# A change to a kernel

A Trainium2 kernel in raw Bass. Each change is traced through the code before it is run; then its result is given, and at the end why.

## The inputs

From the reference program:

~~~python
kernel_name = 'mk_adaln_attn_ffn_d1_seqx_r4_74dc9a'
~~~

The reference program's inputs, by name, type and shape:

~~~text
x: float32 [64, 64, 256]
itok_B_0_15: int32 [64]
itok_B_0_3: int32 [64]
L0_cond_weight: float32 [16, 256, 256]
L0_cond_bias: float32 [16, 256]
L0_attn_Wq: float32 [256, 256]
L0_attn_bq: float32 [256]
L0_attn_Aq: float32 [8, 256]
L0_attn_Bq: float32 [256, 8]
L0_attn_Wk: float32 [256, 256]
L0_attn_bk: float32 [256]
L0_attn_Ak: float32 [8, 256]
L0_attn_Bk: float32 [256, 8]
L0_attn_Wv: float32 [256, 256]
L0_attn_bv: float32 [256]
L0_attn_Av: float32 [8, 256]
L0_attn_Bv: float32 [256, 8]
L0_attn_Wo: float32 [256, 256]
L0_attn_bo: float32 [256]
L0_attn_Ao: float32 [8, 256]
L0_attn_Bo: float32 [256, 8]
L0_attn_rezero: float32 [1]
L0_cond2_lora_A: float32 [4, 16, 256]
L0_cond2_lora_B: float32 [4, 256, 16]
L0_cond2_lang_embed: float32 [4, 256]
L0_ffn_Ws1: float32 [256, 1024]
L0_ffn_bs1: float32 [1024]
L0_ffn_Ws2: float32 [512, 256]
L0_ffn_bs2: float32 [256]
L0_ffn_We1: float32 [12, 256, 1536]
L0_ffn_be1: float32 [12, 1536]
L0_ffn_We2: float32 [12, 768, 256]
L0_ffn_be2: float32 [12, 256]
L0_ffn_Wr: float32 [256, 12]
L0_ffn_br: float32 [12]
~~~

## The kernel

This version passes the check below. Parts that the changes do not touch are left out, as marked.

~~~python
import numpy as np
import concourse.bass as bass
from concourse import mybir
from contextlib import ExitStack
P = 128
B, S, D = 64, 64, 256
H, HD = 16, 16
NCAT, NLANG, RANK, LR = 16, 4, 16, 8
NE, HR, HS = 12, 768, 512
TAU = 1.5
TOK = B * S
NT = TOK // P
KC = D // P
U = 2 * P
# ... lines 15 to 20 left out
NS = (2 * TOK + NE * (P - 1)) // P
NJ, NJS = HR // 2 // P, HS // 2 // P
CW = 2 * P
UNITS = NE * NJ + NJS
HH = NJ * P
E2 = HR // P * D
SCRATCH = 14240
PAIRS, TB = 2 * NT, 4
BATCHES = PAIRS // TB
PAD_ROW = 2 * TOK
RING = 6
YR = 3
# ... lines 33 to 39 left out
def adaln_attn_moe(nc, args, out):
    f32, bf16, i32, u32 = mybir.dt.float32, mybir.dt.bfloat16, mybir.dt.int32, mybir.dt.uint32
    ALU, ACT, AX = mybir.AluOpType, mybir.ActivationFunctionType, mybir.AxisListType
    ds = bass.ds
# ... lines 44 to 46 left out
    with ctx:
        def sb(name, shape, dt=f32):
            return ctx.enter_context(nc.sbuf_tensor(name, shape, dt))
        def sem(name):
            return ctx.enter_context(nc.semaphore(name))
# ... lines 52 to 54 left out
        col, at = {}, 0
# ... lines 56 to 58 left out
        ident = col["ident"]
        w1m = sb("w1_merged", [P, UNITS * CW])
        w1b = sb("w1_bias", [P, UNITS * P], bf16)
# ... lines 62 to 76 left out
        expert_of = sb("expert_of", [1, NS], i32)
# ... lines 78 to 80 left out
        ws2 = sb("ws2", [P, HS // P, D])
# ... lines 82 to 84 left out
        x2res = arena[:, SCRATCH:]
# ... lines 86 to 153 left out
        r_et = cut(NS, NE)
        r_cmp = r_et.rearrange("p t e -> p (t e)")[:, 0:NE * NT].rearrange("p (e t) -> p e t", e=NE)
        r_ef = cut(NS)
# ... lines 157 to 161 left out
        l_ps = cut(NJ * P)
        l_be1 = cut(NJ * P)
        l_rest = cut(NJ * P)
        l_high = cut(NJ * P // 2).bitcast(bf16)
        l_mid = cut(NJ * P // 2).bitcast(bf16)
        lg_parts = cut(NT // 2, NLANG, NE)
        inv_T = cut(D)
        stage_w = [stage[:, j * 1024:(j + 1) * 1024].rearrange("p (c r n) -> p c r n", c=KC, r=4) for j in range(NJ)]
# ... lines 170 to 175 stand in the diff
        s_rowT = [cut(P) for _ in range(2)]
        s_wide = [cut(2 * P) for _ in range(2)]
        s_langT = [cut(P).bitcast(bf16) for _ in range(2)]
        cut = Cut(ltT)
        w1x = [cut(NJ * CW) for _ in range(2)]
        w1bx = [cut(NJ * P // 2) for _ in range(2)]
        gated_be2 = [cut(D) for _ in range(2)]
        cut = Cut(stage)
# ... lines 184 to 191 stand in the diff
        s_ones = sem("s_ones")
        d_x = [sem(f"d_x{s}") for s in range(2)]
        d_cw = [sem(f"d_cw{s}") for s in range(2)]
        d_cb = [sem(f"d_cb{s}") for s in range(2)]
        d_be1, d_ws2 = sem("d_be1"), sem("d_ws2")
        s_const, s_hot, s_sp1, s_sp1c, s_mrg, s_mrgc, r_lang_ok, ar_ps, ar_sb = [sem(n) for n in (
            "s_const", "s_hot", "s_sp1", "s_sp1c", "s_mrg", "s_mrgc", "r_lang_ok", "ar_ps", "ar_sb")]
        l_sum, l_cut = sem("l_sum"), sem("l_cut")
        s_first, s_values = sem("s_first"), sem("s_values")
        s_zero, s_row_rest, s_pad = sem("s_zero"), sem("s_row_rest"), sem("s_pad")
        chain = sem("chain")
        (c_ps, c_ok, cT_ps, cT_sb, xbo_sb, xres_sb, q_ps, q_sb, k_ps, v_ps, k_sb, v_sb, s_ps, max_sb, shift_sb,
         prob_sb, pT_ps, pTa_sb, pTv_sb, o_ps, rsum_sb, inv_sb, wide_sb, invT_ps, invT_sb, o_sb, att_ps, x2_sb, x2T_ps, x2T_sb,
         t_ps, t_sb, tT_ps, tT_sb, lg_sb, kept_t, kept_x2) = [sem(n) for n in (
# ... lines 206 to 208 left out
        d_stage = [sem(f"d_stage{j}") for j in range(NJ)]
        d_w2, d_be2, d_gated, gate_col = sem("d_w2"), sem("d_be2"), sem("d_gated"), sem("gate_col")
        tile_hot, ids_hot, ids_ps, ids_sb = sem("tile_hot"), sem("ids_hot"), sem("ids_ps"), sem("ids_sb")
        merge_ps, merge_sb, pair_bias, r_gap, r_exp, r_chosen, r_rank, r_slots, r_gates, r_done = [sem(n) for n in (
            "merge_ps", "merge_sb", "pair_bias", "r_gap", "r_exp", "r_chosen", "r_rank", "r_slots", "r_gates", "r_done")]
# ... lines 214 to 221 stand in the diff
        near_loads = [(bo_bc, a["bo_rows"]), (bv_half, a["bv_half"])]
        rest_loads = [
            (ba[:, :, :].rearrange("p c n -> p (c n)"), a["lora_ba"]), (consts[:, EARLY:], a["consts"][:, EARLY:]),
            (lang_i[:, :], a["lang_of"]), (lang_b[:, :], a["lang_rows"]),
            (a_rows, a["lora_a"]), (aT.rearrange("p c l n -> p (c l n)"), a["lora_aT"])]
# ... lines 227 to 233 left out
        def copy_first(engine, copy, t, s, j):
            e = engine.value_load(expert_of[0:1, ds(t, 1)], min_val=0, max_val=NE - 1)
            copy(w1x[s % 2][:, j * CW:(j + 1) * CW], w1m[:, ds(e * (NJ * CW) + j * CW, CW)]).then_inc(w1x_ok[j], 1)
# ... lines 237 to 239 left out
        def _(sp):
# ... lines 241 to 243 left out
            def first_of(e, j):
                return a["we1"][ds(e, 1), j, :, :].rearrange("o p n -> (o p) n")
            def load_x(i, s):
                sp.dma_start(x_in[s], a["x_both"][ds(i, 1), :, :].rearrange("o p n -> (o p) n")).then_inc(d_x[s], 16)
            def load_condition(i, s):
                cats = [sp.value_load(cat_i[0:1, ds(i * 2 + b, 1)], min_val=0, max_val=NCAT - 1) for b in range(2)]
                for b, cat in enumerate(cats):
                    sp.dma_start(cond_w[s][:, b].rearrange("p c n -> p (c n)"), a["cond_w"][ds(cat, 1), :, :].rearrange(
                        "o p n -> (o p) n")).then_inc(d_cw[s], 16)
                for b, cat in enumerate(cats):
                    sp.dma_start(cond_bias[s][b * S:(b + 1) * S, :], a["L0_cond_bias"][ds(cat, 1), :].rearrange(
# ... lines 255 to 261 left out
            def load_be1(g):
                sp.dma_start(l_be1, a["be1_rows"][ds(g, 1), :, :].rearrange("o p n -> (o p) n")).then_inc(d_be1, 16)
# ... lines 264 to 283 left out
            sp.dma_start(ws2[:, :, :].rearrange("p k n -> p (k n)"), a["ws2"]).then_inc(d_ws2, 16)
# ... lines 285 to 310 left out
            def store_out(n, d_out):
                sp.wait_ge(comb_ok, n + 1)
                sp.dma_start(out_rows[ds(n * P, P), :], x2res[:, ds(n * D, D)]).then_inc(d_out, 16)
# ... lines 314 to 332 left out
        def _(pool):
# ... lines 334 to 338 left out
            def residual(i, odd):
# ... lines 340 to 345 left out
                nc.gpsimd.tensor_tensor(x_res[s], x_in[s][:, 0:D], bo_rz, ALU.add).then_inc(xbo_sb, 1)
            def residual_c(i, odd):
# ... lines 348 to 350 left out
                nc.gpsimd.tensor_tensor(x_res[s], x_res[s], c_sb, ALU.add).then_inc(xres_sb, 1)
            def keep(i, odd):
                pool.wait_ge(x2_sb, i + 1)
                nc.gpsimd.tensor_tensor(x2res[:, ds(i * D, D)], x2[int(odd)], bs2_bc[:, :], ALU.add).then_inc(kept_x2, 1)
# ... lines 355 to 358 left out
            def cut_bias(g, units, dst):
# ... lines 360 to 362 left out
                if not isinstance(g, int) or g > 0:
                    pool.wait_ge(l_cut, 4 * g)
                nc.gpsimd.tensor_tensor(l_rest[:, 0:n], l_ps[:, 0:n], l_be1[:, 0:n], ALU.add).then_inc(l_sum, 1)
                pool.wait_ge(l_sum, g + 1)
                nc.gpsimd.tensor_tensor(l_high[:, 0:n], l_rest[:, 0:n], col["past_high"].to_broadcast([P, n]),
                                        ALU.mult).then_inc(l_cut, 1)
                pool.wait_ge(l_cut, 4 * g + 1)
                nc.gpsimd.tensor_tensor(l_rest[:, 0:n], l_rest[:, 0:n], l_high[:, 0:n], ALU.subtract).then_inc(l_cut, 1)
                pool.wait_ge(l_cut, 4 * g + 2)
                nc.gpsimd.tensor_tensor(l_mid[:, 0:n], l_rest[:, 0:n], col["past_mid"].to_broadcast([P, n]),
                                        ALU.mult).then_inc(l_cut, 1)
                pool.wait_ge(l_cut, 4 * g + 3)
                nc.gpsimd.tensor_tensor(dst, l_rest[:, 0:n], l_mid[:, 0:n], ALU.subtract).then_inc(l_cut, 1)
# ... lines 376 to 387 left out
            pool.dma_start(out_rows[TOK:TOK + P, :], zero_out).then_inc(d_dummy, 16)
# ... lines 389 to 398 left out
            cut_bias(0, NJS, w1b[:, NE * NJ * P:])
            with pool.Fori(0, NE) as e:
                tile_steps(2 * e + 3, True)
                tile_steps(2 * e + 4, False)
                cut_bias(e + 1, NJ, w1b[:, ds(e * (NJ * P), NJ * P)])
# ... lines 404 to 411 left out
            for k in range(2):
# ... lines 413 to 415 left out
                pool.dma_start(gated_rows[k * TOK:(k + 1) * TOK, :].rearrange("(t p) n -> p t n", p=P),
                               lrows[:, :, :]).then_inc(d_gated, 16)
                pool.wait_ge(d_gated, 16 * k + 16)
            def load_rows(t, s):
                pool.indirect_dma_start(s_row[s], None, gated_rows,
                                        bass.IndirectOffsetOnAxis(from_row[:, t:t + 1], 0)).then_inc(d_row[s], 16)
            def add_rows(t, s):
                pool.wait_ge(y_ok, t + 1)
                if t > 0:
                    pool.wait_ge(d_add, 16 * t)
                pool.wait_ge(d_dummy, 16)
                pool.indirect_dma_start(out_rows,
                                        bass.IndirectOffsetOnAxis(to_row[:, t:t + 1], 0),
# ... lines 429 to 436 stand in the diff
                load_rows(s, s)
            pool.wait_ge(r_done, 1)
            pool.wait_ge(shx_ok, TOK // U)
            pool.wait_ge(l_cut, 4 * (NE + 1))
            for t in range(2):
# ... lines 442 to 456 stand in the diff
            copy = nc.scalar.copy
            for n in range(4):
                act.dma_start(low[32 * n:32 * n + LR, :], a["low"][n]).then_inc(d_low, 16)
            act.dma_start(consts[:, 0:EARLY], a["consts"][:, 0:EARLY]).then_inc(d_first, 16)
            act.dma_start(small, a["small"]).then_inc(d_first, 16)
# ... lines 462 to 466 left out
            def merge_copy(n, j, at_col):
                act.wait_ge(merge_ps, n + 1)
                copy(w1m[:, ds(at_col, CW)], ps[:, 6, 0:CW])
                copy(l_ps[:, j * P:(j + 1) * P], ps[:, 6, CW:CW + P]).then_inc(merge_sb, 1)
            def pair_bias_copy(e):
                act.wait_ge(merge_ps, 2 * e + 3)
                act.wait_ge(l_sum, e + 1)
                copy(l_ps[:, 0:2 * P], ps[:, 7, D:D + 2 * P]).then_inc(pair_bias, 1)
            def pair_copy(e):
                copy(w1m[:, ds(e * (NJ * CW), 2 * CW)], ps[:, 6, 0:2 * CW]).then_inc(merge_sb, 1)
            def cT_copy(i):
                act.wait_ge(cT_ps, i + 1)
                copy(cT, ps[:, 5, 0:D].rearrange("p (c n) -> p c n", c=KC)).then_inc(cT_sb, 1)
# ... lines 480 to 485 left out
            def exps(i):
                for half in range(2):
                    act.wait_ge(shift_sb, 2 * i + (half + 1))
                    part = probs[:, 512 * half:512 * half + 512]
                    nc.scalar.activation(part, part, ACT.Exp).then_inc(prob_sb, 1)
            def pT_copy(i):
                act.wait_ge(pT_ps, 2 * i + 1)
                copy(probsT[:, 0:4, :].rearrange("p a n -> p (a n)"), ps[:, 0, :]).then_inc(pTa_sb, 1)
# ... lines 494 to 502 left out
            def invT_copy(i):
# ... lines 504 to 506 left out
                copy(inv_T, ps[:, 7, D:2 * D]).then_inc(invT_sb, 1)
            def x2T_copy(i):
                act.wait_ge(x2T_ps, i + 1)
                copy(x2T, ps[:, 7, 0:D].rearrange("p (c n) -> p c n", c=KC)).then_inc(x2T_sb, 1)
            def tT_copy(i):
                act.wait_ge(tT_ps, i + 1)
                copy(ltT[:, ds(i * P, P)], ps[:, 6, 0:P]).then_inc(tT_sb, 1)
            def routers_copy():
                act.wait_ge(s_sp1, 1)
                copy(wr[0:NLR + NLANG, :], ps[0:NLR + NLANG, 6, 0:NE]).then_inc(s_sp1c, 1)
# ... lines 517 to 540 left out
            for j in range(NJS):
                tile_steps(1 + j, merged=dict(n=j, j=j, at_col=(NE * NJ + j) * CW))
            with act.Fori(0, NE) as e:
# ... lines 544 to 546 left out
                tile_steps(i + 1, pair_of=e, merged=dict(n=2 * e + 3, j=2, at_col=e * (NJ * CW) + 2 * CW))
            for i in range(2 * NE + 3, NT):
                tile_steps(i)
            def unit_copy(u, half):
                copy(sh_x[:, half, :], ltT[:, ds(u * U, U)])
                copy(sh_lang[:, half, :, :], langB[:, :, ds(u * (U // S), U // S)]).then_inc(shx_ok, 1)
# ... lines 553 to 568 left out
            with act.Fori(1, TOK // U // 2 - 1) as w:
# ... lines 570 to 572 left out
            def widen(t, s, arrived):
                act.wait_ge(d_row[s], arrived)
                if not isinstance(t, int) or t > 1:
                    act.wait_ge(rowT_ps, t - 1)
                copy(s_wide[s % 2][:, 0:P].rearrange("p (d n) -> p d n", d=2),
# ... lines 578 to 608 stand in the diff
            def link(ins):
                links[0] += 1
                ins.then_inc(chain, 1)
                dve.wait_ge(chain, links[0])
            V = nc.vector
            def low_rank_weight(at, n):
                dve.wait_ge(s_mrg, at + 1)
                dve.wait_ge(d_wT[n], 16)
                flat = wm[n].rearrange("p c n -> p (c n)")
                ins = V.scalar_tensor_tensor(out=flat, in0=ps[:, 7 if n == 3 else n, :], scalar=1.0 / LR, in1=flat,
                                             op0=ALU.mult, op1=ALU.add)
                if n < 3:
                    ins.then_inc(s_mrgc, 1)
                else:
                    link(ins)
                    V.tensor_scalar(flat, flat, rz, None, ALU.mult).then_inc(s_mrgc, 1)
            def c_add(i, odd):
# ... lines 626 to 630 left out
                V.tensor_tensor(c_sb, ps[:, 5, 0:D], cond_bias[s], ALU.add).then_inc(c_ok, 1)
            def k_spread(i):
                dve.wait_ge(k_ps, i + 1)
                for m in range(KC):
                    last = V.scalar_tensor_tensor(
                        out=kD[:, m], in0=ps[:, 4, m * P:(m + 1) * P].unsqueeze(1).to_broadcast([P, 2, P]),
                        scalar=bk_col[:, m:m + 1], in1=col["kmask"].unsqueeze(2).to_broadcast([P, 2, P]),
                        op0=ALU.add, op1=ALU.mult)
                last.then_inc(k_sb, 1)
            def v_spread(i, odd):
                dve.wait_ge(v_ps, i + 1)
                for h in range(2):
                    r = slice(h * S, (h + 1) * S)
                    last = V.tensor_tensor(
# ... lines 645 to 647 left out
                        ALU.add)
                last.then_inc(v_sb, 1)
            scores = ps[:, 0:4, 0:256].rearrange("p g (h k) -> p g h k", k=S)
            def shift(i):
# ... lines 652 to 655 left out
                for half in range(2):
# ... lines 657 to 659 left out
                    dve.wait_ge(max_sb, 2 * i + (half + 1))
# ... lines 661 to 668 left out
            def sums(i):
# ... lines 670 to 672 left out
                V.tensor_reduce(rsum, probs.rearrange("p (a k) -> p a k", k=S), AX.X, ALU.add).then_inc(rsum_sb, 1)
# ... lines 674 to 678 left out
            def normalize(i):
# ... lines 680 to 683 left out
                V.tensor_tensor(oT.rearrange("p c n -> p (c n)"), ps[:, 7, 0:D], inv_T, ALU.mult).then_inc(o_sb, 1)
            def x2_add(i, odd):
# ... lines 686 to 690 left out
                V.tensor_tensor(x2[s], ps[:, 7, 0:D], x_res[s], ALU.add).then_inc(x2_sb, 1)
            def lang_routers():
                dve.wait_ge(s_sp1c, 1)
                V.tensor_tensor(r_lang[0:TW, :].rearrange("p (l n) -> p l n", l=NLANG),
                                wr[0:TW, :].unsqueeze(1).to_broadcast([TW, NLANG, NE]),
                                col["block"][0:TW, :].rearrange("p (l n) -> p l n", l=NLANG),
                                ALU.mult).then_inc(r_lang_ok, 1)
            def router_consts():
# ... lines 699 to 702 left out
                V.tensor_scalar(e_bc.rearrange("p l n -> p (l n)"),
                                ps[:, 6, KC * NLANG * NE:(KC + 1) * NLANG * NE], 1.0 / TAU, None,
                                ALU.mult).then_inc(ar_sb, 1)
# ... lines 706 to 711 left out
            def t_mask(i):
# ... lines 713 to 720 left out
                V.tensor_tensor(trow, t_all[:, :, 0:RANK].unsqueeze(1).to_broadcast([P, 2, NLANG, RANK]),
                                hot.unsqueeze(1).unsqueeze(3).to_broadcast([P, 2, NLANG, RANK]), ALU.mult).then_inc(t_sb, 1)
            def logit_sum(i):
                dve.wait_ge(t_sb, i + 1)
                V.tensor_reduce(logits[:, ds(i, 1), :].rearrange("p o n -> p (o n)"),
                                lrow.rearrange("p l n -> p n l"), AX.X, ALU.add).then_inc(lg_sb, 1)
# ... lines 727 to 760 left out
            V.tensor_scalar(bq_quarter, bq_col, 0.25, None, ALU.mult).then_inc(s_first, 1)
# ... lines 762 to 765 left out
            V.tensor_scalar(bo_rz, bo_bc, rz, None, ALU.mult).then_inc(s_first, 1)
# ... lines 767 to 773 left out
                V.tensor_scalar(langB[:, hf, :], lang_tmp, col["half"][:, hf:hf + 1], None, ALU.mult)
# ... lines 775 to 794 left out
            def chosen_experts():
                V.tensor_tensor(chosen.rearrange("p (t e) -> p t e", e=NE), r_m1, r_m2, ALU.add).then_inc(r_chosen, 1)
# ... lines 797 to 821 left out
            def hot_ids(q):
                at = ds(q * TB, TB)
# ... lines 824 to 829 left out
            def hot_batch(q, buf):
                at = hot_ids(q)
# ... lines 832 to 836 left out
                V.tensor_tensor(hot_id[buf][:, :, :, :],
                                hot_tile[:, :, :].unsqueeze(2).to_broadcast([P, TB, 2, NS]),
                                id_parts[:, at, :].unsqueeze(3).to_broadcast([P, TB, 2, NS]),
                                ALU.mult).then_inc(ids_hot, 1)
            def row_numbers():
# ... lines 842 to 848 left out
                V.tensor_tensor(to_row[:, :], u, v, ALU.add).then_inc(ids_sb, 1)
            def gates():
# ... lines 851 to 853 left out
                V.tensor_tensor(gate[:, 1, :], gate[:, 0, :], r_d, ALU.mult).then_inc(r_gates, 1)
            def tile_experts():
# ... lines 856 to 858 left out
                V.tensor_scalar(expert_of[:, :], r_ef[0:1, :], -1.0, None, ALU.add).then_inc(r_done, 1)
            def sh_multiply(u, half):
                for hf in range(2):
                    dve.wait_ge(shg_ok, 2 * u + (hf + 1))
                    V.tensor_tensor(sh_aT[half][:, 2 * hf:2 * hf + 2, :].rearrange("p k n -> p (k n)"), ps[:, hf, :],
                                    sh_g[hf], ALU.mult).then_inc(sha_ok, 1)
            def combine(u, v, half):
                n = 2 * u + v
                dve.wait_ge(shy_ps, n + 1)
                V.tensor_tensor(x2res[:, ds(n * D, D)], x2res[:, ds(n * D, D)], ps[:, 4 + v, half * D:(half + 1) * D],
                                ALU.add).then_inc(comb_ok, 1)
# ... lines 870 to 880 left out
            dve.wait_ge(l_cut, 4 * (NE + 1))
# ... lines 882 to 887 left out
            for v in range(2):
                combine(0, v, 0)
# ... lines 890 to 892 left out
            for v in range(2):
                combine(1, v, 1)
# ... lines 895 to 897 left out
            for v in range(2):
                combine(2, v, 0)
# ... lines 900 to 902 left out
            for v in range(2):
                combine(3, v, 1)
            def shared_two(w, last=False, batch=None):
# ... lines 906 to 910 left out
                for v in range(2):
                    combine(2 * w, v, 0)
# ... lines 913 to 918 left out
                for v in range(2):
                    combine(2 * w + 1, v, 1)
            shared_two(2, batch=0)
            with dve.Fori(3, 2 + BATCHES // 4) as w:
                shared_two(w, batch=4 * w - 8)
            row_numbers()
# ... lines 925 to 943 stand in the diff
                    dve.wait_ge(y_ok, t - 1)
# ... lines 945 to 985 stand in the diff
            def warm(n):
                for _ in range(n):
                    mm(ps[:, 6, 0:P], ones_b[:, :], ones_b[:, :], start=True, stop=True)
            def router_rows():
                pe.wait_ge(d_rest, REST)
                for c in range(KC):
                    last = mm(ps[0:NLR + NLANG, 6, 0:NE], ba[:, c, 0:NLR + NLANG], wr_raw[:, c, :], start=(c == 0),
                              stop=(c == KC - 1))
                last.then_inc(s_sp1, 1)
            def low_rank_products():
                pe.wait_ge(d_low, 16 * 4)
                for k in range(KC):
                    for n in PROJECTIONS:
                        r = slice(32 * n, 32 * n + LR)
                        last = mm(ps[:, 7 if n == 3 else n, k * D:(k + 1) * D], low[r, k * P:(k + 1) * P], low[r, D:2 * D],
# ... lines 1001 to 1003 left out
            def router_products():
                pe.wait_ge(r_lang_ok, 1)
                n = NLANG * NE
                for c in range(KC):
                    mm(ps[:, 6, c * n:(c + 1) * n], a_rows[:, c * P:(c + 1) * P], r_lang[0:NLR, :], start=True, stop=True)
                mm(ps[:, 6, KC * n:(KC + 1) * n], ones_f[NLR:TW, :], r_lang[NLR:TW, :], start=True,
                   stop=True).then_inc(ar_ps, 1)
            def condition(i, odd):
# ... lines 1012 to 1016 left out
                for b in range(2):
                    for k in range(KC):
                        last = mm(ps[b * S:(b + 1) * S, 5, 0:D], xT[s][:, k, b * S:(b + 1) * S],
                                  cond_w[s][:, b, k, :], start=(k == 0), stop=(k == KC - 1))
                last.then_inc(c_ps, 1)
            def c_transpose(i):
                pe.wait_ge(c_ok, i + 1)
                for c in range(KC):
                    last = tr(ps[:, 5, c * P:(c + 1) * P], c_sb[:, c * P:(c + 1) * P], ident)
# ... lines 1026 to 1111 left out
            def row_transpose(i):
                pe.wait_ge(t_sb, i + 1)
                tr(ps[:, 6, 0:P], trow.rearrange("p d l r -> p (d l r)"), ident).then_inc(tT_ps, 1)
# ... lines 1115 to 1207 left out
            with pe.Fori(0, NE) as e:
# ... lines 1209 to 1213 left out
            def hidden(u, half, hf):
                if hf == 0:
                    pe.wait_ge(shx_ok, u + 1)
                if not (isinstance(u, int) and u == 0):
                    pe.wait_ge(sha_ok, 2 * u + (hf - 1))
                for j in range(NJS):
                    unit = NE * NJ + j
                    for g in range(2):
                        r = 2 * g + hf
                        mm(ps[:, r, j * U:(j + 1) * U].rearrange("p (b n) -> p b n", n=S),
                           w1b[64 * g:64 * g + 64, unit * P:(unit + 1) * P],
                           sh_lang[64 * g:64 * g + 64, half, hf, :].unsqueeze(2).to_broadcast([64, U // S, S]),
                           start=True, stop=False)
                    for g in range(2):
                        last = mm(ps[:, 2 * g + hf, j * U:(j + 1) * U],
# ... lines 1229 to 1241 stand in the diff
            pe.wait_ge(merge_sb, n_merge)
            low_rank(NT - 2, n_merge)
            inverse_transpose(NT - 1)
            hidden(0, 0, 0)
            output(NT - 1)
# ... lines 1247 to 1253 left out
            def ranks():
                pe.wait_ge(r_chosen, 1)
                n = NT * NE
                mm(ps[:, 6, 0:n], tri_b[:, :], chosen, start=True, stop=False)
                for back in range(1, NT):
                    mm(ps[:, 6, back * NE:n], ones_b[:, :], chosen[:, 0:n - back * NE], start=False,
                       stop=(back == NT - 1))
                mm(ps[:, 7, 0:n], ones_b[:, :], chosen, start=True, stop=True).then_inc(r_rank, 1)
            def shared_next(u, half):
                for hf in range(2):
                    hidden(u + 1, 1 - half, hf)
                shared_out(u, half)
            pe.wait_ge(tT_sb, NT)
            pe.wait_ge(d_ws2, 16)
            shared_out(0, 0)
# ... lines 1269 to 1271 left out
            shared_out(1, 1)
            def row_ids(q, buf):
                pe.wait_ge(ids_hot, q + 1)
                for j in range(TB):
                    last = mm(ps[:, 6, 0:2 * NS], hot_pos[buf][:, j, :],
# ... lines 1277 to 1280 left out
            def shared_two(w, batch=None):
                for half in range(2):
                    shared_next(2 * w + half, half)
                    if batch is not None:
                        for b in range(2):
                            row_ids(batch + (2 * half + b), b)
            shared_two(1)
            shared_two(2, batch=0)
            with pe.Fori(3, 1 + BATCHES // 4) as w:
                shared_two(w, batch=4 * w - 8)
            shared_two(1 + BATCHES // 4, batch=BATCHES - 4)
            shared_two(2 + BATCHES // 4)
# ... lines 1293 to 1357 stand in the diff
    cols = {
        "ident": np.eye(P), "tri": (p[:, None] < p[None, :]),
        "kmask": ((p[:, None] % 32) // HD == np.arange(2)[None, :]),
        "count_down": np.broadcast_to(NE - np.arange(NE), (P, NE)),
        "tile_start": np.broadcast_to(P * np.arange(NT), (P, NT)),
        "slot_tile": np.broadcast_to(np.arange(NS), (P, NS)),
# ... lines 1364 to 1369 left out
        "half": (p[:, None] % 64 // 32 == np.arange(2)),
# ... lines 1371 to 1375 left out
    for name, n in CONST_COLS.items():
        c[:, at:at + n] = cols[name]
        at += n
# ... lines 1379 to 1386 left out
def layouts(inputs):
# ... lines 1388 to 1393 left out
    at = {}
    pos = 0
    for name, n in SMALL_COLS.items():
        at[name] = slice(pos, pos + n)
# ... lines 1398 to 1448 left out
~~~

## The check

Each version is built for the chip and then run in the instruction-level simulator with its race detector on. The run must end, and the outputs must be finite and agree with the reference within bounds. A version can fail by a data race, a semaphore race, a deadlock, NaN or inf, wrong values, a read of memory that it has not written, or a refusal by the build. The simulator fills memory that was never written with NaN and refuses most reads of bytes that still belong to an earlier tile.

## Change 1, to the kernel above

~~~diff
--- before.py
+++ after.py
@@ -170,6 +170,7 @@
         cut = Cut(stage)
         g_sb = [cut(HH) for _ in range(2)]
         actT_sb = [cut(2, HH) for _ in range(2)]
+        actT_sb.append(ws2[:, 0:NJ, :].rearrange("p k n -> p (k n)").rearrange("p (h n) -> p h n", h=2))
         y_sb = [cut(D) for _ in range(YR)]
         cut = Cut(lrows)
         s_row = [cut(TWP) for _ in range(RING)]
@@ -184,8 +185,11 @@
         sh_g = [cut(2 * U) for _ in range(2)]
         sh_aT = [cut(HS // P, U) for _ in range(2)]
         ps = ctx.enter_context(nc.psum_tensor("ps", [P, 8, 512], f32))
-        first_out = [ps[:, 2 * g:2 * g + 2, :].rearrange("p b n -> p (b n)")[:, 0:2 * HH].rearrange(
-            "p (j h n) -> p j h n", h=2, n=P) for g in range(2)]
+        hidden_ps = ps[:, 0:6, :].rearrange("p b n -> p (b n)").rearrange(
+            "p (g s j h n) -> p s g j h n", g=2, s=2, h=2, n=P)
+        def first_out(t, s):
+            return hidden_ps[:, 0 if s % 2 == 1 or isinstance(t, int) and t == 0 else 1]
+        last_shared = [ps[:, 6, 0:D], ps[:, 7, 0:D]]
         d_cat, d_first, d_near, d_rest, d_low, d_first_x, d_bs2, d_zero = [sem(n) for n in (
             "d_cat", "d_first", "d_near", "d_rest", "d_low", "d_first_x", "d_bs2", "d_zero")]
         d_wT = [sem(f"d_wT{c}") for c in "qkvo"]
@@ -214,8 +218,8 @@
         d_row = [sem(f"d_row{s}") for s in range(RING)]
         d_add = sem("d_add")
         w1x_ok, w1bx_ok, wide_ok = [sem(f"w1x_ok{j}") for j in range(NJ)], sem("w1bx_ok"), sem("wide_ok")
-        (rowT_ps, rowT_sb, h_ps, g_ok, act_ok, gb_ok, y_ps, y_ok) = [sem(n) for n in (
-            "rowT_ps", "rowT_sb", "h_ps", "g_ok", "act_ok", "gb_ok", "y_ps", "y_ok")]
+        (rowT_ps, rowT_sb, h_first, h_ps, g_ok, act_ok, gb_ok, y_ps, y_ok) = [sem(n) for n in (
+            "rowT_ps", "rowT_sb", "h_first", "h_ps", "g_ok", "act_ok", "gb_ok", "y_ps", "y_ok")]
         d_out_low, d_out_high, d_dummy = [sem(n) for n in ("d_out_low", "d_out_high", "d_dummy")]
         shx_ok, sh_ps, shg_ok, sha_ok, shy_ps, comb_ok = [sem(n) for n in (
             "shx_ok", "sh_ps", "shg_ok", "sha_ok", "shy_ps", "comb_ok")]
@@ -429,8 +433,6 @@
                                         y_sb[t % YR], None, compute_op=ALU.add).then_inc(d_add, 16)
             def copy_last(t):
                 copy_first(pool, nc.gpsimd.tensor_copy, t, t, 2)
-                e = pool.value_load(expert_of[0:1, ds(t, 1)], min_val=0, max_val=NE - 1)
-                nc.gpsimd.tensor_copy(w1bx[t % 2].bitcast(bf16), w1b[:, ds(e * (NJ * P), NJ * P)]).then_inc(w1bx_ok, 1)
             pool.wait_ge(d_zero, 16)
             pool.wait_ge(ids_sb, 2)
             for s in range(RING):
@@ -442,15 +444,26 @@
                 copy_last(t)
             pool.wait_ge(d_out_low, 16 * low_tiles)
             pool.wait_ge(d_out_high, 16 * (NT - low_tiles))
-            for t in range(NS):
-                if t + 2 < NS:
-                    pool.wait_ge(h_ps, t + 1)
-                    copy_last(t + 2)
-                if t > 0:
-                    add_rows(t - 1, (t - 1) % RING)
-                    if t - 1 + RING < NS:
-                        load_rows(t - 1 + RING, (t - 1) % RING)
-            add_rows(NS - 1, (NS - 1) % RING)
+            def next_rows(t):
+                pool.wait_ge(y_ok, t + 1)
+                if t + RING < NS:
+                    load_rows(t + RING, t % RING)
+            pool.wait_ge(h_ps, 1)
+            copy_last(2)
+            for t in range(1, NS, 2):
+                for n in (t + 2, t + 3):
+                    if n < NS:
+                        pool.wait_ge(h_ps, n - 1)
+                        copy_last(n)
+                if t > 1:
+                    add_rows(t - 2, (t - 2) % RING)
+                    next_rows(t - 2)
+                    next_rows(t - 1)
+                add_rows(t - 1, (t - 1) % RING)
+                if t == 1:
+                    next_rows(0)
+            for t in (NS - 2, NS - 1):
+                add_rows(t, t % RING)
             pool.wait_ge(d_add, 16 * NS)
         @block.scalar
         def _(act):
@@ -578,31 +591,49 @@
                      s_row[s][:, 0:NLR].unsqueeze(1).to_broadcast([P, 2, NLR]))
                 copy(s_wide[s % 2][:, P:2 * P].rearrange("p (d n) -> p d n", n=BW),
                      s_row[s][:, NLR:TWP].unsqueeze(1).to_broadcast([P, P // BW, BW])).then_inc(wide_ok, 1)
-            def gelus(t, s):
+            def gelus(t, s, turn_of=None):
                 act.wait_ge(h_ps, t + 1)
+                if s % 2 == 1:
+                    act.wait_ge(h_first, turn_of)
                 for hf in range(2):
-                    nc.scalar.activation(g_sb[hf].rearrange("p (j n) -> p j n", n=P), first_out[1][:, :, hf, :],
+                    if not isinstance(t, int) or t > 0:
+                        act.wait_ge(act_ok, 2 * t + (hf - 1))
+                    nc.scalar.activation(g_sb[hf].rearrange("p (j n) -> p j n", n=P), first_out(t, s)[:, 1, :, hf, :],
                                          ACT.Gelu).then_inc(g_ok, 1)
-            def routed_tiles(q, last=False):
-                left = NS % RING if last else RING + 2
-                for s in range(min(left, RING)):
-                    t = RING * q + s
-                    gelus(t, s)
-                    if s + 2 < left:
-                        copy_first(act, copy, t + 2, s, 0)
-                        widen(t + 2, (s + 2) % RING, 16 * q + (16 if s + 2 < RING else 32))
+            def tile_weights(t, s):
+                copy_first(act, copy, t, s, 0)
+                e = act.value_load(expert_of[0:1, ds(t, 1)], min_val=0, max_val=NE - 1)
+                copy(w1bx[s % 2].bitcast(bf16), w1b[:, ds(e * (NJ * P), NJ * P)]).then_inc(w1bx_ok, 1)
+            def two_tiles(t, k, q):
+                for d in range(2):
+                    gelus(t + d, k + d, 3 * q + (k + 1) // 2)
+                    if not (isinstance(t, int) and t + d + 2 >= NS):
+                        tile_weights(t + d + 2, k + d + 2)
+                for d in (4, 5):
+                    if not (isinstance(t, int) and t + d >= NS):
+                        widen(t + d, (k + d) % RING, 16 * q + 16 * ((k + d) // RING) + 16)
             shared_gelu(TOK // U - 2)
             act.wait_ge(r_done, 1)
             act.wait_ge(shx_ok, TOK // U)
+            act.wait_ge(l_cut, 4 * (NE + 1))
             for t in range(2):
                 widen(t, t, 16)
             for t in range(2):
-                copy_first(act, copy, t, t, 0)
+                tile_weights(t, t)
             shared_gelu(TOK // U - 1)
-            routed_tiles(0)
-            with act.Fori(1, NS // RING) as q:
-                routed_tiles(q)
-            routed_tiles(NS // RING, last=True)
+            widen(2, 2, 16)
+            gelus(0, 0)
+            tile_weights(2, 2)
+            for t in (3, 4):
+                widen(t, t, 16)
+            for k in (1, 3, 5):
+                two_tiles(k, k, 0)
+            with act.Fori(1, NS // RING - 1) as q:
+                for k in (1, 3, 5):
+                    two_tiles(RING * q + k, k, q)
+            for k in (1, 3, 5):
+                two_tiles(NS - 3 - RING + k, k, NS // RING - 1)
+            two_tiles(NS - 2, 1, NS // RING)
         @block.vector
         def _(dve):
             links = [0]
@@ -925,19 +956,24 @@
             tile_experts()
             shared_two(2 + BATCHES // 4)
             sh_multiply(TOK // U - 1, 1)
-            def rowT_copy(t, s):
-                dve.wait_ge(rowT_ps, t + 1)
-                V.tensor_copy(s_rowT[s % 2], ps[:, 7, 0:P])
+            def rowT_copy(t, s, ready):
+                at = D * (1 - s % 2)
+                dve.wait_ge(rowT_ps, ready)
+                V.tensor_copy(s_rowT[s % 2], ps[:, 7, at:at + P])
                 for hf in range(2):
-                    last = V.tensor_scalar(s_langT[s % 2][:, hf * P:(hf + 1) * P], ps[:, 7, P:2 * P],
+                    last = V.tensor_scalar(s_langT[s % 2][:, hf * P:(hf + 1) * P], ps[:, 7, at + P:at + 2 * P],
                                            col["half"][:, hf:hf + 1], None, ALU.mult)
                 last.then_inc(rowT_sb, 1)
-            def multiply(t, s, hf):
-                dve.wait_ge(g_ok, 2 * t + (hf + 1))
-                if isinstance(t, int) and t < 2 and hf == 0:
-                    dve.wait_ge(shy_ps, NT - 2 + 2 * t)
-                V.tensor_tensor(actT_sb[s % 2][:, hf, :].rearrange("p (j n) -> p j n", n=P), first_out[0][:, :, hf, :],
-                                g_sb[hf].rearrange("p (j n) -> p j n", n=P), ALU.mult).then_inc(act_ok, 1)
+            def multiply(t, s):
+                for hf in range(2):
+                    dve.wait_ge(g_ok, 2 * t + (hf + 1))
+                    if hf == 0 and isinstance(t, int) and t < 3:
+                        dve.wait_ge(shy_ps, NT - 2 if t == 0 else NT)
+                    elif hf == 0:
+                        dve.wait_ge(y_ps, t - 2)
+                    V.tensor_tensor(actT_sb[s % 3][:, hf, :].rearrange("p (j n) -> p j n", n=P),
+                                    first_out(t, s)[:, 0, :, hf, :], g_sb[hf].rearrange("p (j n) -> p j n", n=P),
+                                    ALU.mult).then_inc(act_ok, 1)
             def gate_bias(t, s):
                 e = dve.value_load(expert_of[0:1, ds(t, 1)], min_val=0, max_val=NE - 1)
                 if not (isinstance(t, int) and t < 2):
@@ -945,41 +981,58 @@
                 V.tensor_scalar(gated_be2[s % 2], be2_bc[:, ds(e * D, D)], s_row[s][:, W_COL:W_COL + 1], None,
                                 ALU.mult).then_inc(gb_ok, 1)
             def add_bias(t, s):
+                bank = 6 if s % 2 == 1 or isinstance(t, int) and t == 0 else 7
                 dve.wait_ge(y_ps, t + 1)
                 dve.wait_ge(gb_ok, t + 1)
                 if not (isinstance(t, int) and t < YR):
                     dve.wait_ge(d_add, 16 * t - 16 * (YR - 1))
-                V.scalar_tensor_tensor(out=y_sb[s % YR], in0=ps[:, 4 + s % 2, 0:D],
+                V.scalar_tensor_tensor(out=y_sb[s % YR], in0=ps[:, bank, 0:D],
                                        scalar=s_row[s][:, W_COL:W_COL + 1], in1=gated_be2[s % 2],
                                        op0=ALU.mult, op1=ALU.add).then_inc(y_ok, 1)
-            def routed_tiles(q, first=False, last=False):
-                for s in range(NS % RING if last else RING):
-                    t = RING * q + s
-                    if not (last and s == NS % RING - 1):
-                        rowT_copy(t + 1, s + 1)
-                    for hf in range(2):
-                        multiply(t, s, hf)
-                    if first and s == 0:
-                        for v in range(2):
-                            combine(TOK // U - 1, v, 1)
-                    if not last or s + 2 < NS % RING:
-                        copy_first(dve, V.tensor_copy, t + 2, s, 1)
-                    gate_bias(t, s)
-                    if not (first and s == 0):
-                        add_bias(t - 1, (s - 1) % RING)
+            def combine_last(v):
+                n = NT - 2 + v
+                dve.wait_ge(shy_ps, n + 1)
+                V.tensor_tensor(x2res[:, ds(n * D, D)], x2res[:, ds(n * D, D)], last_shared[v], ALU.add).then_inc(comb_ok, 1)
+            def two_tiles(t, k):
+                known = isinstance(t, int)
+                multiply(t, k)
+                if not (known and t + 2 >= NS):
+                    for d in (2, 3):
+                        rowT_copy(t + d, (k + d) % RING, t + 4)
+                    copy_first(dve, V.tensor_copy, t + 2, k, 1)
+                if not (known and t == 1):
+                    gate_bias(t - 2, (k - 2) % RING)
+                gate_bias(t - 1, (k - 1) % RING)
+                if not (known and t == 1):
+                    add_bias(t - 2, (k - 2) % RING)
+                multiply(t + 1, k + 1)
+                if not (known and t + 2 >= NS):
+                    copy_first(dve, V.tensor_copy, t + 3, k + 1, 1)
+                add_bias(t - 1, (k - 1) % RING)
             dve.wait_ge(r_done, 1)
             dve.wait_ge(shx_ok, TOK // U)
-            rowT_copy(0, 0)
+            rowT_copy(0, 0, 1)
             for t in range(2):
                 copy_first(dve, V.tensor_copy, t, t, 1)
             for v in range(2):
                 combine(TOK // U - 2, v, 0)
+            for t in (1, 2):
+                rowT_copy(t, t, 3)
+            multiply(0, 0)
+            copy_first(dve, V.tensor_copy, 2, 2, 1)
+            for v in range(2):
+                combine_last(v)
             dve.wait_ge(d_be2, 16)
-            routed_tiles(0, first=True)
+            for k in (1, 3, 5):
+                two_tiles(k, k)
             with dve.Fori(1, NS // RING) as q:
-                routed_tiles(q)
-            routed_tiles(NS // RING, last=True)
-            add_bias(NS - 1, (NS - 1) % RING)
+                for k in (1, 3, 5):
+                    two_tiles(RING * q + k, k)
+            two_tiles(NS - 2, 1)
+            for t in (NS - 2, NS - 1):
+                gate_bias(t, t % RING)
+            for t in (NS - 2, NS - 1):
+                add_bias(t, t % RING)
         @block.tensor
         def _(pe):
             mm, tr = nc.tensor.matmul, nc.tensor.transpose
@@ -1229,13 +1282,15 @@
                                   w1m[64 * g:64 * g + 64, unit * CW + hf * P:unit * CW + (hf + 1) * P],
                                   sh_x[64 * g:64 * g + 64, half, :], start=False, stop=True)
                 last.then_inc(sh_ps, 1)
-            def shared_out(u, half):
+            def shared_out(u, half, into=None):
                 pe.wait_ge(sha_ok, 2 * u + 2)
                 for v in range(2):
-                    if not (isinstance(u, int) and u == 0):
+                    if into and v == 1:
+                        pe.wait_ge(rowT_sb, 3)
+                    elif not into and not (isinstance(u, int) and u == 0):
                         pe.wait_ge(comb_ok, 2 * u + (v - 1))
                     for k in range(HS // P):
-                        last = mm(ps[:, 4 + v, half * D:(half + 1) * D], sh_aT[half][:, k, v * P:(v + 1) * P],
+                        last = mm(into[v] if into else ps[:, 4 + v, half * D:(half + 1) * D], sh_aT[half][:, k, v * P:(v + 1) * P],
                                   ws2[:, k, :], start=(k == 0), stop=(k == HS // P - 1))
                     last.then_inc(shy_ps, 1)
             pe.wait_ge(l_cut, 4 * (NE + 1))
@@ -1293,65 +1348,80 @@
             for hf in range(2):
                 hidden(TOK // U - 1, 1, hf)
             def rows_transpose(t, s):
+                at = D * (1 - s % 2)
                 pe.wait_ge(wide_ok, t + 1)
-                if not isinstance(t, int) or t > 0:
-                    pe.wait_ge(rowT_sb, t)
-                tr(ps[:, 7, 0:P], s_wide[s % 2][:, 0:P], ident)
-                tr(ps[:, 7, P:2 * P], s_wide[s % 2][:, P:2 * P], ident).then_inc(rowT_ps, 1)
+                if isinstance(t, int) and t == 3:
+                    pe.wait_ge(comb_ok, NT)
+                elif not (isinstance(t, int) and t < 5) and s % 2 == 1:
+                    pe.wait_ge(y_ok, t - 4)
+                tr(ps[:, 7, at:at + P], s_wide[s % 2][:, 0:P], ident)
+                tr(ps[:, 7, at + P:at + 2 * P], s_wide[s % 2][:, P:2 * P], ident).then_inc(rowT_ps, 1)
             def first_layer(t, s):
                 pe.wait_ge(rowT_sb, t + 1)
-                if not isinstance(t, int) or t > 0:
-                    pe.wait_ge(act_ok, 2 * t)
+                if isinstance(t, int) and t == 0:
+                    pe.wait_ge(sha_ok, 2 * (TOK // U))
+                    pe.wait_ge(comb_ok, NT - 3)
+                elif isinstance(t, int) and t == 2:
+                    pe.wait_ge(comb_ok, NT - 2)
+                    pe.wait_ge(act_ok, 2)
                 else:
-                    pe.wait_ge(sha_ok, 2 * (TOK // U))
+                    pe.wait_ge(act_ok, 2 * t if s % 2 == 1 else 2 * t - 2)
                 pe.wait_ge(w1bx_ok, t + 1)
                 for j in range(NJ):
                     at = slice(j * P, (j + 1) * P)
                     for g in range(2):
-                        mm(first_out[g][:, j].rearrange("p h n -> p (h n)"),
+                        mm(first_out(t, s)[:, g, j].rearrange("p h n -> p (h n)"),
                            w1bx[s % 2].bitcast(bf16)[64 * g:64 * g + 64, at],
                            s_langT[s % 2][64 * g:64 * g + 64, :], start=True, stop=False)
                     pe.wait_ge(w1x_ok[j], t + 1)
                     for hf in range(2):
                         for g in range(2):
-                            last = mm(first_out[g][:, j, hf, :],
+                            last = mm(first_out(t, s)[:, g, j, hf, :],
                                       w1x[s % 2][64 * g:64 * g + 64, j * CW + hf * P:j * CW + (hf + 1) * P],
                                       s_rowT[s % 2][64 * g:64 * g + 64, :], start=False, stop=(hf == 1))
+                    if j == 0 and s % 2 == 0 and not (isinstance(t, int) and t == 0):
+                        last.then_inc(h_first, 1)
                 last.then_inc(h_ps, 1)
-            def second_layer(t, s, e):
+            def second_layer(t, s):
+                e = pe.value_load(expert_of[0:1, ds(t, 1)], min_val=0, max_val=NE - 1)
+                bank = 6 if s % 2 == 1 or isinstance(t, int) and t == 0 else 7
+                if not (isinstance(t, int) and t == 0):
+                    pe.wait_ge(y_ok, max(t - 1, 1) if isinstance(t, int) else t - 1)
+                if bank == 7:
+                    pe.wait_ge(rowT_sb, min(t + 5, NS) if isinstance(t, int) else t + 5)
                 for hf in range(2):
                     pe.wait_ge(act_ok, 2 * t + (hf + 1))
-                    if hf == 0 and isinstance(t, int) and t < 2:
-                        pe.wait_ge(comb_ok, NT)
-                    elif hf == 0:
-                        pe.wait_ge(y_ok, t - 1)
                     for j in range(NJ):
-                        last = mm(ps[:, 4 + s % 2, 0:D], actT_sb[s % 2][:, hf, j * P:(j + 1) * P],
+                        last = mm(ps[:, bank, 0:D], actT_sb[s % 3][:, hf, j * P:(j + 1) * P],
                                   arena[:, ds(e * E2 + (NJ * hf + j) * D, D)], start=(hf == 0 and j == 0),
                                   stop=(hf == 1 and j == NJ - 1))
                 last.then_inc(y_ps, 1)
-            def expert(t):
-                return pe.value_load(expert_of[0:1, ds(t, 1)], min_val=0, max_val=NE - 1)
-            def routed_tiles(q, last=False):
-                left = NS % RING if last else RING + 2
-                for s in range(min(left, RING)):
-                    t = RING * q + s
-                    if s + 1 < left:
-                        first_layer(t + 1, s + 1)
-                    if s + 2 < left:
-                        rows_transpose(t + 2, s)
-                    second_layer(t, s, expert(t))
+            def two_tiles(t, k):
+                known = isinstance(t, int)
+                for d in (0, 1):
+                    first_layer(t + d, k + d)
+                for d in (2, 3):
+                    if not (known and t + d >= NS):
+                        rows_transpose(t + d, (k + d) % RING)
+                for d in (2, 1):
+                    if not (known and t < d):
+                        second_layer(t - d, (k - d) % RING)
             rows_transpose(0, 0)
             shared_out(TOK // U - 2, 0)
             first_layer(0, 0)
-            rows_transpose(1, 1)
-            shared_out(TOK // U - 1, 1)
+            for t in (1, 2):
+                rows_transpose(t, t)
+            shared_out(TOK // U - 1, 1, into=last_shared)
             pe.wait_ge(d_w2, 16 * NE)
             pe.wait_ge(r_done, 1)
-            routed_tiles(0)
+            for k in (1, 3, 5):
+                two_tiles(k, k)
             with pe.Fori(1, NS // RING) as q:
-                routed_tiles(q)
-            routed_tiles(NS // RING, last=True)
+                for k in (1, 3, 5):
+                    two_tiles(RING * q + k, k)
+            two_tiles(NS - 2, 1)
+            for t in (NS - 2, NS - 1):
+                second_layer(t, t % RING)
 def shape_constants():
     c = np.zeros((P, sum(CONST_COLS.values())), np.float32)
     at, p = 0, np.arange(P)
~~~

### Trace

1. Hunks in order.
 - `actT_sb` gains a third buffer, a view of `ws2[:, 0:NJ, :]` (768 floats = 2×384).
 - `first_out` becomes a function over PSUM banks 0-5. `last_shared` is the low half of banks 6 and 7.
 - Semaphore `h_first` is new.
 - Pool: the `w1bx` copy leaves `copy_last`; the tail is regrouped with `next_rows`.
 - ACT: `gelus` waits on `h_first` and `act_ok`; `tile_weights` writes `w1bx`; `two_tiles` widens 4 and 5 ahead.
 - DVE: `rowT_copy` uses a half of bank 7 by parity; `multiply` uses `s % 3` and `y_ps`; `add_bias` reads bank 6 or 7; `combine_last` is new.
 - PE: `shared_out(..., into)`, `rows_transpose`, `first_layer`, `second_layer` and pair order change.

2. Constants: NT=32, NS=9716//128=75, RING=6, NS//RING=12, NJ=3, HH=384. `hidden_ps` is 3072 floats, with g stride 1536, s stride 768 and j stride 256. Buffer 0 (odd tiles and tile 0) is bank 0 and 1-low for g=0, bank 3 and 4-low for g=1. Buffer 1 is 1-high and 2, then 4-high and 5. Every matmul output of 256 columns stays in one bank, and the two row tiles g=0 and g=1 never share a bank.

3. Coverage. PE, DVE: k=1,3,5 give tiles 1-6, q=1..11 give 7-72, then 73,74. ACT: q=1..10 in the loop, then `NS - 3 - RING + k` = 67,69,71, then 73. Pool: t=1..73 adds t-2 and t-1, then 73,74; loads 6..74 come from `next_rows(0..68)`. All 75 tiles appear once in each.

4. Do the buffers collide in banks 1 and 4? `first_layer(t)` odd waits `act_ok` ≥ 2t, so multiply(t-1), and the Gelu before it, are done. `first_layer(t+1)` writes 1-high and 4-high at j=0 while tile t sits in 1-low and 4-low. ACT waits `h_first` ≥ `3 * q + (k + 1) // 2`: tile 1→1, tile 67→34, tile 73→37. The increment comes on even tiles ≥2, so count (t+1)/2 is exactly first_layer(t+1) j=0. The Trainium skill's TensorE page has matmuls start and complete in program order, so the g=0 write is done too. Later j=1,2 go to banks 2 and 5. DVE reads only 0-2, ACT only 3-5. No shared bank at one time.

5. Do `start=True` flags destroy open sums? The Trainium skill's PSUM page says the flag clears bits for the whole bank, not data. Each j group is finished before the next starts, and g=0/g=1 are in separate banks. Finished data stays.

6. Bank 7, pair t odd. T(t+2) waits `y_ok` ≥ t-2, which is add_bias(t-3), the previous even reader. The rowT copies of t and t+1 were awaited by first_layer. `rowT_copy` waits `rowT_ps` ≥ t+4, after both transposes. second_layer(t-1) waits `rowT_sb` ≥ t+4. At tile 72, min(77,75)=75; at 74, 75. The even transpose follows the odd one's wait. Bank 6: tile n waits `y_ok` ≥ n-1, releasing n-2; tile 1 waits 1, releasing tile 0. Each reader is covered.

7. Handover from the shared expert. first_layer(0) writes banks 0,1,3,4: `sha_ok` ≥ 32 frees 0-3, `comb_ok` ≥ 29 frees bank 4 (n=28). Bank 5 waits until first_layer(2), `comb_ok` ≥ 30. shared_out(15) v=0 writes bank 6, whose DVE readers precede combine(14,0) on DVE. v=1 writes bank 7 after `rowT_sb` ≥ 3. T(3) waits `comb_ok` ≥ 32, also ordering second_layer(0) after combine_last(0).

8. SBUF aliases in `stage`: sh_g [0,1024), sh_aT [1024,2048) and [2048,3072). g_sb [0,768), actT [768,1536), [1536,2304), y_sb [2304,3072). g_sb is written after h_ps, so after sha_ok 32. actT[0] overlaps sh_aT[0]: `shy_ps` ≥ 30, after shared_out(14). actT[1] and the `ws2` view wait `shy_ps` ≥ 32, the last reader of sh_aT[1] and ws2. y_sb is written after combine_last on DVE. From tile 3, `y_ps` ≥ t-2 means second_layer(t-3) has released `t % 3`.

9. Is index parity kept? (k-2)%6 at k=1 is 5, and tile 6q-1 has remainder 5, so the `%2` and `%3` selections agree. copy_first(t+3, k+1) has equal parity. Widen(t+d) waits 16(q+(k+d)//6+1), the floor(n/6)+1-th load of that slot. These match.

10. `s_rowT[(t+1)%2]` is overwritten by rowT_copy(t+3): does first_layer(t+1) still read it? `rowT_ps` ≥ t+4 follows it in PE order, so it is finished. `s_wide`: the printed wait `rowT_ps` ≥ t-1 releases T(t-2). `w1x`/`w1bx`: ACT copies tile t+2 after `h_ps` ≥ t+1, Pool waits `h_ps` ≥ n-1, DVE waits via g_ok. `w1bx_ok` has ACT as its sole incrementer. ACT's new `l_cut` wait of 52 covers the w1b reads, and `shx_ok` frees ltT. g_sb reuse: `act_ok` ≥ 2t-1+hf is multiply(t-1,hf).

11. `gated_be2`: gate_bias(t-1) waits `y_ok` ≥ t-2, and add_bias(t-3) came at the end of the previous pair. The four-step order gate, gate, add, add keeps `gb_ok` counts right. y_sb: `d_add` ≥ 16t-32 releases tile t-3. s_row reload waits `y_ok` ≥ t+1, past gate_bias and add_bias.

12. Deadlock, start: widen(0), widen(1), tile_weights, T(0), rowT_copy(0), shared_out(14), combine(14), first_layer(0). Then ACT widen(2) comes before gelus(0), enabling T(1),T(2), rowT_copy(1,2), shared_out(15) v=1. multiply(0) then combine_last; neither needs w2 or Pool's output stores. first_layer(1) has its rows and weights.

13. Deadlock, middle pair t. first_layer(t,t+1) need multiply(t-1). T(t+2),T(t+3) need widens from the previous ACT pair and add_bias(t-3). multiply(t+1) needs second_layer(t-2), which needs multiply(t-2) and `y_ok` ≥ t-3. second_layer(t-1) needs rowT_copy(t+3), placed before add_bias(t-2) on DVE. Widen(t+5) needs next_rows(t-1), so add_bias(t-1), which needs gelus(t+1), earlier on ACT. Widen(6) likewise needs add_bias(0). add_bias(t-1) needs add_rows(t-4), in Pool's earlier iteration. No cycle. The last pair has no transposes or copies, all guarded by `>= NS`.

14. Legality: Pool touches only SBUF; each VectorE operation has one PSUM tensor input; reads crossing a bank boundary existed in the old layout. One added semaphore is small. The left-out `Cut` and SP store lines are not altered.

15. No fault emerges. The riskiest new access is the Gelu and multiply on bank 4-low and 1-low while PE fills the high halves. `act.wait_ge(h_first, turn_of)` closes it. The forecast is a pass, with residual risk in hidden lines and in the many bank 7 handovers.

Verdict before the run: it passes the check (chance of passing: 88 in 100).

### Result

The version passed the check. It also gave the right result on a Trainium2 chip.

## Why change 1 passed

A near version deadlocked:

~~~text
DeadlockException: Deadlock detected!
simulate(): machine quiescent with 5 timeline(s) still parked — deadlock:
  The program has branches, so an instruction said to be still to come may never run.
  Core 0: ACT is stuck at I-4260 (EventSemaphore, just before kernel.py:590): d_row3 (Sem199) is 192 and must be >= 208. Everything found on this core that adds to it has run; PL I-2959 (DMACopy, kernel.py:424) is the last in program order.
[cut]
~~~

From that version to this one:

~~~diff
--- before.py
+++ after.py
@@ -629,7 +629,9 @@
             for k in (1, 3, 5):
                 two_tiles(k, k, 0)
-            with act.Fori(1, NS // RING) as q:
+            with act.Fori(1, NS // RING - 1) as q:
                 for k in (1, 3, 5):
                     two_tiles(RING * q + k, k, q)
+            for k in (1, 3, 5):
+                two_tiles(NS - 3 - RING + k, k, NS // RING - 1)
             two_tiles(NS - 2, 1, NS // RING)
         @block.vector
~~~

The easiest place to break was the end of ACT's look-ahead. `two_tiles` widens four and five tiles ahead, and its guard, `if not (isinstance(t, int) and t + d >= NS)`, drops a tile only when `t` is a Python integer. Inside `act.Fori` it never drops one.

NS is 75, so the tiles are 0 to 74. In the near version `act.Fori(1, NS // RING)` also ran q=11. At k=5 the pair starts at 71, and `widen` for tile 75 has slot (5+4)%6=3 and waits for 16·11+16+16=208. Slot 3 is loaded for tiles 3, 9, ..., 69. That is 12 loads, or 192, and Pool's `if t + RING < NS` allows no more. The message shows exactly this: `d_row3` is 192 and must be >= 208.

The passing version stops the loop at q=10 and emits pairs 67, 69 and 71 with known `t`. For 71 both 75 and 76 meet the guard and are dropped. The kept waits still fit: tile 71, slot 5, waits for 192, its twelfth load.

DVE and PE may keep `Fori(1, NS // RING)`, because they look only two and three ahead: 71+3=74. These rules come from the code, and the message confirms the count. The PSUM handovers hold by their own waits, such as `act.wait_ge(h_first, turn_of)`.

The trace in hindsight. Steps 4, 6, 7 and 8 close the PSUM and SBUF handovers with printed waits, and their counts hold. Steps 3 and 9 list ACT's peeled pairs 67, 69, 71 and the `d_row` formula. However, the trace never asks what pair 71 would widen. Step 13 credits the `>= NS` guard for the last pair only, and does not say that the guard works only for a known `t`, which is where the near version hung. Step 10 leans on `ltT` and `w1b` uses that are partly left out, and step 7 on left-out readers of bank 6. The result settles the deadlock question for this run, and the chip gave the right result.

To carry over. When a change lengthens the look-ahead of a loop whose bounds guard tests `isinstance(t, int)`, compute the furthest tile touched by the last symbolic trip and compare its semaphore target with the loads really issued.
